# A change to a kernel

A Trainium2 kernel in raw Bass. Each change is traced through the code before it is run; then its result is given, and at the end why.

## The inputs

The reference program's inputs, by name, type and shape:

~~~text
x: float32 [1250, 768]
src: int32 [20000]
dst: int32 [20000]
edge_type_8: int32 [20000]
edge_weight: float32 [20000]
L0_gnn_W1: float32 [768, 2048]
L0_gnn_att_src1: float32 [4, 512]
L0_gnn_att_dst1: float32 [4, 512]
L0_gnn_b1: float32 [2048]
L0_gnn_W2: float32 [2048, 768]
L0_gnn_att_src2: float32 [1, 768]
L0_gnn_att_dst2: float32 [1, 768]
L0_gnn_b2: float32 [768]
L1_gnn_W1: float32 [8, 768, 768]
L1_gnn_root1: float32 [768, 768]
L1_gnn_b1: float32 [768]
L1_gnn_W2: float32 [8, 768, 768]
L1_gnn_root2: float32 [768, 768]
L1_gnn_b2: float32 [768]
L2_gnn_Wd: float32 [768, 24]
L2_gnn_bd: float32 [24]
L2_gnn_Wu: float32 [24, 768]
L2_gnn_bu: float32 [768]
L2_gnn_W1: float32 [768, 256]
L2_gnn_b1: float32 [256]
L2_gnn_W2: float32 [256, 768]
L2_gnn_b2: float32 [768]
L3_gnn_W: float32 [64, 64]
L3_gnn_attn_l: float32 [1, 12, 64]
L3_gnn_attn_r: float32 [1, 12, 64]
L3_gnn_W_res: float32 [64, 64]
~~~

## The kernel

This version passes the check below. Parts that the changes do not touch are left out, as marked.

~~~python
from contextlib import ExitStack
import concourse.bass as bass
from concourse import mybir
F32 = mybir.dt.float32
F32R = mybir.dt.float32r
BF16 = mybir.dt.bfloat16
F16 = mybir.dt.float16
I32 = mybir.dt.int32
ALU = mybir.AluOpType
ACT = mybir.ActivationFunctionType
AX_X = mybir.AxisListType.X
P = 125
# ... lines 13 to 16 left out
    def mark(self, ins):
        ins.then_inc(self.done, 1)
        self.k += 1
# ... lines 20 to 25 left out
        self.before = self.base + self.k
# ... lines 27 to 30 left out
def build(nc, a, out):
    N, D = a["x"].shape
    E, = a["src"].shape
    NT = N // P
    KD = D // 128
# ... lines 36 to 81 left out
    with ExitStack() as ctx:
# ... lines 83 to 88 left out
        bank = [ctx.enter_context(nc.psum_tensor(f"bank{i}", [128, 512], F32)) for i in range(8)]
# ... lines 90 to 123 left out
        def placed(name, at, *shape, dt=F32R):
# ... lines 125 to 135 left out
            return v.rearrange(f"p ({' '.join(names)}) -> p {' '.join(names)}", **dict(zip(names, shape)))
# ... lines 137 to 174 left out
        H_AT = [node, 2 * node]
        H_HI = 2 * node + NT * C0
        HT_AT = node + NT * C0 + 2 * C0
        SCORE_AT = H_HI + NT * C0
# ... lines 179 to 188 left out
        S_ROW = W2_SET[1] + 2 * W2C
# ... lines 190 to 196 left out
        def cut(at, *shape, dt=F32, parts=128):
# ... lines 198 to 206 left out
            if len(shape) > 1:
                v = v.rearrange(f"p ({' '.join(names)}) -> p {' '.join(names)}", **dict(zip(names, shape)))
            return v
        node_a = cut(0, NT, D, parts=P)
        node_b = cut(node, NT, D, parts=P)
        xT = cut(2 * node, KD, N)
        rest = fixed
        mask = cut(rest, NT, N, parts=P)
# ... lines 215 to 279 left out
        h_raw = [cut(o, NT, C0, parts=P) for o in H_AT]
# ... lines 281 to 286 left out
        mask_slot = [cut(S_ROW + N, N, parts=P), cut(SCORE_AT + 2 * N, N, parts=P)]
# ... lines 288 to 297 left out
        al3 = cut(rest + NT * N + node, 2, NT, H3, parts=P)
        at = rest + NT * N + node + 2 * NT * H3
        att3 = cut(at, KD, 2, 2)
        logit3 = cut(at + 4 * KD, KD, 2, 2)
# ... lines 302 to 335 left out
        mask_d = dram("mask_d", [N, N])
        own_mask_d = dram("own_mask_d", [N, N])
        h_d = dram("h_d", [H0, N, C0])
# ... lines 339 to 368 left out
        w3_cleared, w3_loaded, w3_turned, w3T_ready = sem("w3_cleared"), sem("w3_loaded"), sem("w3_turned"), sem("w3T_ready")
# ... lines 370 to 372 left out
        mask_stored, mask_loaded = [sem(f"mask_stored{i}") for i in range(2)], sem("mask_loaded")
# ... lines 374 to 379 left out
        bulk_loaded = sem("bulk_loaded")
# ... lines 381 to 387 left out
        group_taken, acc_loaded, acc_ready, x_saved = sem("group_taken"), sem("acc_loaded"), sem("acc_ready"), [sem(f"x_saved{i}") for i in range(2)]
        edge_ready, keys_ready, above_ready = sem("edge_ready"), sem("keys_ready"), sem("above_ready")
        sums_made, sums_taken, bins_ready = sem("sums_made"), sem("sums_taken"), sem("bins_ready")
        held_made, held_taken, first_ready = sem("held_made"), sem("held_taken"), sem("first_ready")
        rank_made, rank_taken = sem("rank_made"), sem("rank_taken")
        order_filled, order_placed, order_loaded = sem("order_filled"), sem("order_placed"), sem("order_loaded")
        pool_done = sem("pool_done")
        own_stored = [sem("own_stored_first"), sem("own_stored_rest")]
        weight_high, weight_low = sem("weight_high"), sem("weight_low")
        h_stored = [sem(f"h_stored{i}") for i in range(4)]
        h_loaded, feature_high, feature_low = sem("h_loaded"), sem("feature_high"), sem("feature_low")
        al_done, al_turned, al_ready = sem("al_done"), sem("al_turned"), sem("al_ready")
        mask_in, score_high, hT_high = [sem(f"mask_in{i}") for i in range(2)], sem("score_high"), sem("hT_high")
        dense_high, dense_low = sem("dense_high"), sem("dense_low")
        mm_made, mm_taken = sem("mm_made"), sem("mm_taken")
        sqrt_in, sqrt_done = sem("sqrt_in"), sem("sqrt_done")
# ... lines 404 to 409 stand in the diff
        def next_phase(eng):
            n = phases[eng] = phases.get(eng, 0) + 1
            eng.drain().then_inc(phase_end, 1)
            eng.wait_ge(phase_end, 5 * n)
        def arrive(eng):
            phases[eng] = phases.get(eng, 0) + 1
            eng.drain().then_inc(phase_end, 1)
        def unit(u):
            return u + 1 + PRE
        def piece(u, c):
            return 3 * u + c + 1 + 3 * PRE
        counts = {}
        def tick(name, by=1):
            counts[name] = counts.get(name, 0) + by
            return counts[name]
# ... lines 425 to 451 left out
        def dve_scale(dve, chain, t, to, tiles):
# ... lines 453 to 455 left out
            for d in tiles:
                dve.tensor_scalar(to[:, d], t[:, d], moments[:, d, 0:1], rstd[:, d:d + 1], op0=ALU.subtract, op1=ALU.mult).then_inc(ln_done, 1)
# ... lines 458 to 466 left out
        def dve_x_low(dve, c, k):
            dve.wait_ge(dense_high, c * KD + k + 1)
            dve.tensor_tensor(x0_lo[k][:, X_CUTS[c]], x0_raw[:, k, X_CUTS[c]], x0_hi[k][:, X_CUTS[c]].bitcast(F32), op=ALU.subtract).then_inc(dense_low, 1)
        def act_w1_high(act, h, k):
            act.wait_ge(w_in_loaded, 16 * (h + 1))
            if h >= 2:
                act.wait_ge(h_made, unit((h - 1) * NT - 1))
            act.copy(w1_hi[h % 2][:, k], w1_raw[h % 2][:, k]).then_inc(weight_high, 1)
        def dve_w1_low(dve, h, k):
            dve.wait_ge(weight_high, h * KD + k + 1)
            dve.tensor_tensor(w1_lo[h % 2][:, k], w1_raw[h % 2][:, k], w1_hi[h % 2][:, k].bitcast(F32), op=ALU.subtract).then_inc(weight_low, 1)
        def act_w2_high(act, h, k):
            act.wait_ge(w_out_loaded, 16 * (KC0 * h + 1))
            act.copy(w2_hi[h % 2][:, k], w2_raw[h % 2][:, k]).then_inc(weight_high, 1)
        def dve_w2_low(dve, h, k):
# ... lines 482 to 488 stand in the diff
        def dve_h_low(dve, h, t):
            dve.wait_ge(feature_high, h * NT + t + 1)
            dve.tensor_tensor(h_lo[h % 2][t], h_raw[h % 2][:, t], h_hi[t].bitcast(F32), op=ALU.subtract).then_inc(feature_low, 1)
        def pe_row_turn(pe, h, to):
            pe.transpose(to, al_s[:, h * NT:(h + 1) * NT], ident[0:P, 0:P]).then_inc(al_turned, 1)
        def act_row_turn(act, h, at):
            act.wait_ge(al_turned, h + 1)
            act.activation(alT[:, h % 2, 0:P], at, ACT.Copy, scale=-1.0).then_inc(al_ready, 1)
        def pe_s_row(pe, h, b0):
            pe.wait_ge(al_ready, h + 1)
            for t in range(NT):
                pe.matmul(bank[b0 + t // 4][0:P, (t % 4) * P:(t % 4 + 1) * P], ident[0:NT, t:t + 1].to_broadcast([NT, P]), alT[:, h % 2, 0:P],
                          start=True, stop=True).then_inc(s_spread, 1)
        def act_s_row(act, h, b0):
            if h:
                act.wait_ge(score_masked, unit(h * NT - 1))
            for c in range(3):
                ins = act_spread(act, h * NT, c, b0, s_row, s_row_low)
            ins.then_inc(s_row_ready, 1)
        def act_take_high(act, u):
            act.wait_ge(agg_made, unit(u - 2))
            for c, (t0, nt) in enumerate(PARTS):
                act.wait_ge(score_turned, piece(u, c))
                act.copy(tsc_hi[:, u % 2, t0:t0 + nt], bank[c][0:P, 0:nt * P].rearrange("p (t n) -> p t n", n=P)).then_inc(score_high, 1)
        def dve_take_low(dve, u):
            for c, (t0, nt) in enumerate(PARTS):
                dve.wait_ge(score_high, 3 * u + c + 1)
                dve.tensor_tensor(tsc_lo[:, u % 2, t0:t0 + nt], bank[c][0:P, 0:nt * P].rearrange("p (t n) -> p t n", n=P),
                                  tsc_hi[:, u % 2, t0:t0 + nt].bitcast(F32), op=ALU.subtract).then_inc(turned_taken, 1)
        def dve_mask(dve, chain, u):
# ... lines 519 to 525 stand in the diff
                pe.wait_ge(turned_taken, piece(u, c))
                for t in range(t0, t0 + nt):
                    if u % NT == 0:
                        if u < H0 * NT:
                            pe.wait_ge(feature_low, u + t + 1)
                        else:
                            pe.wait_ge(dense_low, 2 * KD + t + 1)
                    for b, hi, lo in zip(banks, high(t), low_part(t)):
                        w = hi.shape[-1]
                        for i, (x, y) in enumerate(((tsc_hi, hi), (tsc_hi, lo), (tsc_lo, hi))):
                            ins = pe.matmul(bank[b][0:P, 0:w], x[:, u % 2, t], y, start=(t == 0 and i == 0), stop=(t == NT - 1 and i == 2))
            ins.then_inc(agg_made, 1)
        def pe_hidden_turn(pe, u):
            pe.wait_ge(hidden_ready, unit(u))
            pe.wait_ge(hT_ready, unit(u - 1))
            for k in range(KC0):
# ... lines 542 to 563 left out
        def act_wide_high(act, t):
            act.wait_ge(part_taken, unit((H0 - 1) * NT + t))
            act.copy(wide_hi[t], node_a[:, t]).then_inc(dense_high, 1)
# ... lines 567 to 581 left out
        def dve_part(dve, u):
            d = u % NT
            dve.wait_ge(part_made, unit(u))
            for g in range(2):
                v = node_a[:, d, g * HD:(g + 1) * HD]
# ... lines 587 to 591 left out
        def dve_unit_mask(dve, chain, u, lag, d, sc, mask_row, srow, srow_low, ald, between=None):
# ... lines 593 to 613 left out
        def pe_unit_sum(pe, u, tsc, banks, feats):
            pe.wait_ge(agg_taken, unit(u - 2))
            for c, (t0, nt) in enumerate(PARTS):
                pe.wait_ge(turned_taken, piece(u, c))
                for t in range(t0, t0 + nt):
                    for b, f in zip(banks, feats(t)):
# ... lines 620 to 708 left out
        def make_tile(dve, k, before, free, dst, w, hi, lo):
# ... lines 710 to 713 left out
            dve.scalar_tensor_tensor(lo, gathered[:, k], w, hi.bitcast(F32), op0=ALU.mult, op1=ALU.subtract).then_inc(tile_ready, 1)
# ... lines 715 to 718 left out
        def add_group(dve, bank_at, d, taken, used):
# ... lines 720 to 722 left out
            for h in range(2):
                v = node_b[:, bass.ds(d, 1), h * HD:(h + 1) * HD].rearrange("p o c -> p (o c)")
# ... lines 725 to 760 left out
        def pe_tile(pe, k, at, hi, lo, first, last):
            for i, rows in enumerate((hi, lo)):
# ... lines 763 to 797 left out
                with pe.Fori(runs[d], runs[d + 1]) as j:
                    for k in range(GT):
                        pe.wait_ge(tile_ready, (j + past) * GT + (HB * GT + k + 1))
                        pe_tile(pe, k, SUM_BANKS[d % 3], hi_slot[k], lo_slot[k], False, False)
                for h in range(2):
                    ins = pe.matmul(bank[SUM_BANKS[d % 3] + h][0:P, 0:HD], zeros[0:1, 0:P], zeros[0:1, 0:HD], start=False, stop=True)
                ins.then_inc(sum_made, 1)
                if d + 2 < NT:
                    if d:
                        pe.wait_ge(sum_taken, c * NT + d)
                    for h in range(2):
                        pe_root_half(pe, d + 2, h)
                between(d)
        block = ctx.enter_context(nc.Block())
        @block.sync
# ... lines 813 to 825 stand in the diff
                sp.dma_start(w1_raw[h % 2], W1[:, :, h * C0:(h + 1) * C0]).then_inc(w_in_loaded, 16)
            def load_att(h):
                for i, v in enumerate((a["L0_gnn_att_src1"], a["L0_gnn_att_dst1"])):
                    sp.dma_start(att_rows[h % 2][:, i], spread(v[h, :], P)).then_inc(att_loaded, 16)
            def load_b1(h):
                sp.dma_start(b1_row, spread(a["L0_gnn_b1"][h * C0:(h + 1) * C0], P)).then_inc(b1_loaded, 16)
# ... lines 832 to 842 stand in the diff
                sp.wait_ge(weight_taken, 12 * (d + 1))
                sp.dma_start(wadj_d[d], wt[:, d % 2].rearrange("p s c -> p (s c)")).then_inc(wadj_stored[d % 2], 16)
            sp.wait_ge(inv_ready, 1)
            for i in range(4):
                w = min(WIN, P - WIN * i)
                sp.dma_start(inv_d.rearrange("(d n r) o -> n d (r o)", n=P, r=R)[WIN * i:WIN * i + w],
                             inv_count[0:w].rearrange("p (d i) r -> p d i r", i=4)[:, :, i]).then_inc(inv_stored, 16)
            for i in range(2):
                sp.wait_ge(wadj_stored[i], 16 * NT // 2)
            load_w1(1)
            next_phase(sp)
            load_att(1)
            for q in range(H0 * NT):
                h, n = divmod(q, NT)
                sp.wait_ge(h_ready, q + 1)
# ... lines 858 to 918 left out
            for d in range(NT):
                sp.wait_ge(ln_done, d + 1)
                sp.dma_start(x_d[d * P:(d + 1) * P, :], node_b[:, d]).then_inc(x_saved[d % 2], 16)
# ... lines 922 to 929 left out
            next_phase(sp)
            for v, t in ((wd, a["L2_gnn_Wd"].rearrange("(k p) c -> p k c", p=128)), (wu, a["L2_gnn_Wu"]),
                         (bd_col, a["L2_gnn_bd"].rearrange("(p o) -> p o", o=1)), (bu_row, spread(a["L2_gnn_bu"], P)),
                         (gw1, a["L2_gnn_W1"].rearrange("(k p) c -> p k c", p=128)), (gb1_row, spread(a["L2_gnn_b1"], P))):
                sp.dma_start(v, t).then_inc(bulk_loaded, 16)
            sp.dma_start(wadj.rearrange("p d s c -> p d (s c)"), wadj_d.rearrange("d p c -> p d c")).then_inc(wadj_loaded, 16)
            next_phase(sp)
            sp.dma_start(gw2, a["L2_gnn_W2"].rearrange("(k p) c -> p k c", p=128)).then_inc(bulk_loaded, 16)
            sp.dma_start(gb2_row, spread(a["L2_gnn_b2"], P)).then_inc(bulk_loaded, 16)
            sp.wait_ge(w3_cleared, 2)
            for i, v in enumerate((a["L3_gnn_attn_l"], a["L3_gnn_attn_r"])):
                for q in range(2):
                    sp.dma_start(att3[q * C3:(q + 1) * C3, :, i, q], v[0].rearrange("(k q) c -> q c k", q=2)[q],
                                 allow_slow_non_contiguous=True).then_inc(w3_loaded, 16)
            for i, w in enumerate((a["L3_gnn_W"], a["L3_gnn_W_res"])):
# ... lines 945 to 958 stand in the diff
            pool.memset(ones[:], 1.0).then_inc(consts, 1)
            pool.memset(zeros[:], 0.0).then_inc(consts, 1)
            pool.memset(minus_one[:], -1.0).then_inc(consts, 1)
            pool.memset(far[:], ABSENT).then_inc(consts, 1)
            pool.memset(tri, 0.0).then_inc(consts, 1)
            pool.iota(starts.rearrange("p (d i) -> p d i", i=4), pattern=[[P, NT + 1], [WIN, 4]], base=0, channel_multiplier=0,
                      allow_small_or_imprecise_dtypes=True).then_inc(consts, 1)
            pool.wait_ge(consts, 7)
            pool.tensor_copy(bounds[:, 0, 0:NW], starts[:, 0:NW]).then_inc(consts, 1)
            pool.tensor_copy(bounds[:, 1, 0:NW], starts[:, 1:NW + 1]).then_inc(consts, 1)
            pool.affine_select(out=ident[:], in_=ident[:], compare_op=ALU.not_equal, fill=1.0, base=0,
                               pattern=[[-1, 128]], channel_multiplier=1).then_inc(consts, 1)
            pool.affine_select(out=tri[:, 0:NW], in_=tri[:, 0:NW], compare_op=ALU.is_ge, fill=1.0, base=-1,
                               pattern=[[-1, NW]], channel_multiplier=1).then_inc(consts, 1)
            pool.iota(iota_row[:], pattern=[[1, N + 4]], base=0, channel_multiplier=0, allow_small_or_imprecise_dtypes=True).then_inc(consts, 1)
# ... lines 974 to 1024 left out
            for d in range(NT):
                pool.wait_ge(ln_taken, d + 1)
                pool.dma_start(mask_d[d * P:(d + 1) * P, :], mask[:, d]).then_inc(mask_stored[d % 2], 16)
                for e in range(max(d - 1, 0), NT if d == NT - 1 else d):
                    pool.wait_ge(own_ready, e + 1)
                    pool.dma_start(own_mask_d[e * P:(e + 1) * P, :], mask[:, e]).then_inc(own_stored[0 if e < 7 else 1], 16)
# ... lines 1031 to 1059 left out
            pool.memset(node_a, 0.0).then_inc(acc_cleared, 1)
# ... lines 1061 to 1101 left out
            for c in range(2):
                b = a[f"L1_gnn_b{c + 1}"]
                if c:
# ... lines 1105 to 1107 left out
                    pool.dma_start(node_b, x_d.rearrange("(n p) d -> p n d", p=P)).then_inc(acc_loaded, 16)
                if c == 0:
                    runs = tile_runs(mybir.EngineType.Pool)
                    for i in range(2):
                        pool.wait_ge(x_saved[i], 16 * NT // 2)
                    pool.wait_ge(row_turned, 2 * NT)
                    pool.wait_ge(order_loaded, 16)
                    for d in range(NT):
                        pool.dma_start(node_b[:, d], spread(b, P)).then_inc(acc_loaded, 16)
# ... lines 1117 to 1132 left out
        def _(act):
# ... lines 1134 to 1137 left out
            def act_logs(d):
# ... lines 1139 to 1141 left out
                act.activation(ln_row, mask[:, d], ACT.Relu, bias=minus_one[0:P, 0:1]).then_inc(ln_shifted, 1)
# ... lines 1143 to 1145 left out
                act.activation(mask[:, d], mask[:, d], ACT.Relu, scale=-ABSENT, bias=far[0:P, 0:1]).then_inc(far_marked, 1)
# ... lines 1147 to 1150 left out
            for w in range(NW + 3):
# ... lines 1152 to 1164 left out
                if w >= 4 and i < 3:
                    t0, nt = PARTS[i]
                    act.wait_ge(tile_turned, 3 * (d - 1) + i + 1)
                    act.copy(mask[:, d - 1, t0 * P:(t0 + nt) * P], bank[6][0:P, 0:nt * P]).then_inc(tile_taken, 1)
# ... lines 1169 to 1191 left out
            for q in range(H0 * NT):
# ... lines 1193 to 1199 left out
                act.dma_start(h_d[h][n * P:(n + 1) * P, :], h_stage[:, q % 4]).then_inc(h_stored[q % 4], 16)
# ... lines 1201 to 1220 left out
            def load_next(h, s):
# ... lines 1222 to 1227 left out
                if 2 <= s < 2 + NT // 2:
                    for t in (2 * s - 4, 2 * s - 3):
                        act.dma_start(h_raw[h % 2][:, t], h_d[h][t * P:(t + 1) * P, :]).then_inc(h_loaded, 16)
# ... lines 1231 to 1294 left out
            for c in range(2):
# ... lines 1296 to 1332 left out
                        for p in range(2 * (q - LAG) + HR if q >= LAG else 0, min(2 * (q - LAG) + HR + 2, 2 * HIDE)):
                            hidden_act(act, p, past)
                if c == 0:
                    act.wait_ge(w_ready, unit(R * 2))
                    act.dma_start(w_raw[:, 0], half_of(a["L1_gnn_W2"][0], 0)).then_inc(raw_loaded[0], 16)
                def turn_high(e):
                    for b, (k, nk) in enumerate(TURNS):
                        act.wait_ge(row_turned, 2 * NT + 2 * e + b + 1)
                        act.activation(xT_hi[:, k:k + nk, e * P:(e + 1) * P], bank[4 + b][:, 0:nk * P].rearrange("p (k n) -> p k n", k=nk), ACT.Relu).then_inc(turned_high, 1)
                def between_act(d):
                    if c == 0:
                        for e in range(max(d - 2, 0), NT if d == NT - 1 else d - 1):
                            turn_high(e)
                sum_act(act, c, runs, between_act)
                if c == 1:
# ... lines 1348 to 1354 stand in the diff
            act_turn(act, "turn_act", xT, KD)
            act.wait_ge(wadj_loaded, 16)
            for d in range(ADJ[0][1]):
                act.copy(adj_hi[d], wadj[:, d].rearrange("p t c -> p (t c)")).then_inc(dense_high, 1)
            for n in range(NT):
                act.wait_ge(mm_taken, NT + n + 1)
                act.copy(own_hi[0][:, n], xs[:, n]).then_inc(feature_high, 1)
            for d in range(ADJ[0][1], NT):
                act.copy(adj_hi[d], wadj[:, d].rearrange("p t c -> p (t c)")).then_inc(dense_high, 1)
            for d in range(NT):
                act.wait_ge(sum_taken, 2 * NT + d + 1)
                act.copy(own_hi[1][:, d], agg1[:, d]).then_inc(feature_high, 1)
            next_phase(act)
# ... lines 1368 to 1375 stand in the diff
            act.copy(w3T.rearrange("p a b -> p (a b)"), bank[6][:, 0:256]).then_inc(w3T_ready, 1)
            for n in range(NT):
                for g in range(3):
                    q = 3 * n + g
                    act.wait_ge(f_made, q + 1)
                    act.copy(res3[:, n, g * 256:(g + 1) * 256].rearrange("p (c f) -> p c f", c=2),
                             bank[q % 6][0:P, :].rearrange("p (c i f) -> p c i f", c=2, i=2)[:, :, 1]).then_inc(r_taken, 1)
            next_phase(act)
            for c in range(3):
                ins = act_spread(act, V3, c, 5, s_row3[:, 0], s_low3[:, 0])
            ins.then_inc(s_row_ready, 1)
            def act_3(u, k):
                if k + 2 >= 0:
                    act_unit_exp(act, u + (k + 2), k + 2, score3[:, (k + 2) % 4])
                if k + 1 >= 0:
# ... lines 1391 to 1393 left out
                    u = i * PAIR + V3
                    if k + 2 < PAIR or not last:
                        act_3(u, k)
                    elif k + 1 < PAIR:
                        act_unit_take(act, u + (k + 1), turned3[:, (k + 1) % 2])
                    if last and k == PAIR - 3:
                        act_sqrt(act, "sqrt_act", rstd[:, 0:ENDS])
                    q, d = k // NT + 1, k % NT
                    if 3 <= d < 6 and (q == 1 or not last):
                        ins = act_spread(act, u + q * NT, d - 3, 5, s_row3[:, q % 2], s_low3[:, q % 2])
                        if d == 5:
                            ins.then_inc(s_row_ready, 1)
            for k in (-2, -1):
                act_3(V3, k)
            with act.Fori(0, H3 // 2 - 1) as i:
# ... lines 1409 to 1417 stand in the diff
                pe.sem_inc(s, PRE)
            pe.sem_inc(score_turned, 3 * PRE)
            for s in hot_used:
                pe.sem_inc(s, 1)
            pe.wait_ge(consts, 12)
            for i in range(2):
                pe.matmul(bank[6][0:NB, i:i + 1], bounds[:, i], ones[0:1, 0:1], start=True, stop=True)
            pe.wait_ge(diag_ready, 1)
            for i in range(4):
                w = 128 if i % 2 == 0 else ROWS1
                o = 256 * (i // 2) + 128 * (i % 2)
                ins = pe.matmul(bank[7][0:NB, o:o + w], ones[:, 0:NB], diags[:, i, 0:w], start=True, stop=True)
            ins.then_inc(spans_spread, 1)
            pe.wait_ge(reach_ready, 1)
            pe.matmul(bank[6][0:1, 16:16 + NW], reach[:, 4:5], tri, start=True, stop=True)
            pe.matmul(bank[6][0:1, 80:80 + NB], reach[:, 2:3], ident[0:NB, 0:NB], start=True, stop=True).then_inc(table_made, 1)
            for i in range(4):
                pe.matmul(bank[i][:, 0:128], rows[:, i, 0, :], ident[:], start=True, stop=True)
# ... lines 1436 to 1442 stand in the diff
            for w in range(NW + 3):
                d, i = w // 4, w % 4
                if w < NW:
                    if i == 0:
                        first = end if w else 0
                        ends, shifts = window_runs(mybir.EngineType.PE, d)
                    else:
                        first = end
                    end, shift = ends[i], shifts[i]
                    acc = bank[3 * (w % 2):3 * (w % 2) + 3]
                    own = bank[7][:, w * FC:(w + 1) * FC]
                    if w >= 2:
                        pe.wait_ge(count_taken, 3 * (w - 1))
                        pe.wait_ge(weight_taken, 3 * (w - 1))
                    for b in acc:
# ... lines 1458 to 1575 left out
            def turn_first(e):
                pe.wait_ge(ln_done, e + 1)
# ... lines 1578 to 1581 left out
                for b, (k0, nk) in zip(FIRST_BANKS, TURNS):
                    for k in range(nk):
                        ins = pe.transpose(bank[b][:, k * P:(k + 1) * P], node_b[:, e, (k0 + k) * 128:(k0 + k + 1) * 128], ident[0:P, 0:P])
                    ins.then_inc(row_turned, 1)
            turn_first(0)
            for c in range(2):
# ... lines 1588 to 1620 left out
                    product(q % NT, q // NT % 2)
                    if 0 <= q - LAG < HIDE:
                        hidden_pe(pe, c, q - LAG, past, groups)
                def turn_row(e):
                    pe.wait_ge(sum_taken, e + 1)
                    pe.wait_ge(turned_low, 2 * NT + 2 * e)
                    for b, (k0, nk) in enumerate(TURNS):
                        for k in range(nk):
                            ins = pe.transpose(bank[4 + b][:, k * P:(k + 1) * P], node_b[:, e, (k0 + k) * 128:(k0 + k + 1) * 128], ident[0:P, 0:P])
                        ins.then_inc(row_turned, 1)
                def between_pe(d):
                    if c == 0:
                        for e in range(max(d - 1, 0), NT if d == NT - 1 else d):
                            turn_row(e)
                sum_pe(pe, c, runs, between_pe)
# ... lines 1636 to 1642 stand in the diff
                for k in range(KD):
                    ins = pe.matmul(bank[6][0:BOT, 0:nt * P], wd[:, k], xT[:, k, t0 * P:(t0 + nt) * P], start=(k == 0), stop=(k == KD - 1))
                ins.then_inc(t_made, 1)
            pe.wait_ge(t_taken, 3)
            for n in range(NT):
                if n >= 2:
                    pe.wait_ge(mm_taken, n - 1)
                for h in range(2):
                    ins = pe.matmul(bank[2 * (n % 2) + h][0:P, 0:HD], tT[:, n * P:(n + 1) * P], wu[:, h * HD:(h + 1) * HD], start=True, stop=True)
                ins.then_inc(mm_made, 1)
            pe.wait_ge(mm_taken, NT)
            pe_turn(pe, "turn_pe", node_a, KD)
            pe.wait_ge(piece_taken, counts["turn_pe"])
            for n in range(NT):
                if n >= 2:
                    pe.wait_ge(mm_taken, NT + n - 1)
                for k in range(KD):
                    ins = pe.matmul(bank[6 + n % 2][0:P, 0:G2], xT[:, k, n * P:(n + 1) * P], gw1[:, k], start=(k == 0), stop=(k == KD - 1))
                ins.then_inc(mm_made, 1)
            for c in range(2):
                for d in range(NT):
                    q = c * NT + d
                    if q >= 4:
                        pe.wait_ge(sum_taken, 2 * NT + q - 3)
                    if c == 0:
                        pe.wait_ge(dense_low, 2 * KD + NT + d + 1)
                    for t in range(NT):
                        if d == 0:
                            pe.wait_ge(feature_low, (H0 + c) * NT + t + 1)
                        v = slice(t * CT, t * CT + P)
                        for i, (w, own) in enumerate(((adj_hi[d], own_hi[c]), (adj_lo[d], own_hi[c]), (adj_hi[d], own_lo[c]))):
                            ins = pe.matmul(bank[q % 4][0:P, 0:G2], w[:, v], own[:, t], start=(t == 0 and i == 0), stop=(t == NT - 1 and i == 2))
                    ins.then_inc(sum_made, 1)
# ... lines 1676 to 1682 stand in the diff
                for h in range(2):
                    for k in range(KG2):
                        ins = pe.matmul(bank[2 * (n % 2) + h][0:P, 0:HD], zT[:, k, n * P:(n + 1) * P], gw2[:, k, h * HD:(h + 1) * HD],
                                        start=(k == 0), stop=(k == KG2 - 1))
                ins.then_inc(mm_made, 1)
            next_phase(pe)
            pe_turn(pe, "turn_pe", node_b, KD)
            pe.wait_ge(w3_loaded, 16 * 8)
            for i in range(2):
                pe.transpose(bank[6][:, i * 128:(i + 1) * 128], w3[:, i], ident[:])
            pe.matmul(bank[7][:, 0:4 * KD], w3[:, 0], att3.rearrange("p k i q -> p (k i q)"), start=True, stop=True).then_inc(w3_turned, 1)
# ... lines 1694 to 1711 stand in the diff
            for t in range(NT):
                pe_spread(pe, V3 + t, t, 5, s_diag3[:, t % 4])
            pe_unit_turn(pe, V3, score3[:, 0])
            def pe_pair(i, last):
                for k in range(PAIR):
                    u, q, d = i * PAIR + V3, k // NT, k % NT
                    if k + 1 < PAIR or not last:
                        pe_unit_turn(pe, u + (k + 1), score3[:, (k + 1) % 4])
                    h = i * 2 + q
                    pe_unit_sum(pe, u + k, turned3[:, k % 2], [3 + k % 2], lambda t: [node_a[:, t, bass.ds(h * C3, C3)]])
                    if d < NT // 2 and (q == 0 or not last):
                        if d == 0:
                            pe.wait_ge(s_row_ready, h + (H0 + 2))
                        for t in (2 * d, 2 * d + 1):
                            pe_spread(pe, u + ((q + 1) * NT + t), t, 5, s_diag3[:, ((q + 1) * NT + t) % 4])
# ... lines 1727 to 1730 left out
        def _(dve):
# ... lines 1732 to 1795 left out
            def count_own(d):
# ... lines 1797 to 1799 left out
                dve.tensor_tensor(own_far[:, d % 2], mask[:, d, d * P:(d + 1) * P], ident[0:P, 0:P], op=ALU.add).then_inc(own_counted, 1)
            def finish_own(d):
                dve.wait_ge(mask_stored[d % 2], 16 * (d // 2 + 1))
                dve.wait_ge(ln_out, 2 * (d + 1))
                dve.tensor_tensor(mask[:, d, d * P:(d + 1) * P], own_far[:, d % 2], own_ln[:, d % 2], op=ALU.subtract).then_inc(own_ready, 1)
            def take_log(d):
                dve.wait_ge(far_marked, d + 1)
                dve.tensor_tensor(mask[:, d], mask[:, d], ln_row, op=ALU.subtract).then_inc(ln_taken, 1)
# ... lines 1808 to 1897 left out
            def wide_low_part(t):
                dve.wait_ge(dense_high, 2 * KD + t + 1)
                dve.tensor_tensor(wide_lo[t], node_a[:, t], wide_hi[t].bitcast(F32), op=ALU.subtract).then_inc(dense_low, 1)
            def wide_logits(d):
# ... lines 1902 to 1904 left out
                for i, al in ((1, al_d), (0, al_s)):
                    chain(dve.tensor_tensor_reduce(out=wide_out, in0=node_a[:, d], in1=wide_rows[:, i], scale=1.0, scalar=0.0,
# ... lines 1907 to 1955 left out
            def leave_b(u, d):
                r = dve_unit_rden(dve, chain, u, u)
                for g in range(2):
                    v = slice(g * HD, (g + 1) * HD)
                    ins = dve.scalar_tensor_tensor(node_b[:, d, v], bank[3 + 2 * (u % 2) + g][0:P, 0:HD], r, b2_row[:, v], op0=ALU.mult, op1=ALU.add)
# ... lines 1961 to 1965 left out
            def add_x(d):
                dve.wait_ge(x_loaded[d % 2], 16 * (d // 2 + 1))
                dve.tensor_tensor(node_b[:, d], node_b[:, d], x_slot[:, d % 2], op=ALU.add).then_inc(x_used, 1)
                dve.wait_ge(x_used, d + 1)
                dve_stats(dve, chain, node_b, d)
# ... lines 1971 to 1979 left out
            for s in range(NT + 1):
# ... lines 1981 to 1984 left out
                if s == NT - 1:
                    dve_scale(dve, chain, node_b, node_b, range(NT - 2))
# ... lines 1987 to 2008 left out
            dve_scale(dve, chain, node_b, node_b, range(NT - 2, NT))
            for e in range(2, NT):
                first_low(e)
            for c in range(2):
# ... lines 2013 to 2026 left out
                else:
                    dve.wait_ge(bias_loaded, 16)
                    dve.wait_ge(acc_loaded, 16 * (NT + 1))
                    for d in range(NT):
                        chain.mark(dve.tensor_tensor(node_b[:, d], node_b[:, d], bias_row, op=ALU.add))
# ... lines 2032 to 2059 left out
                def take(d):
                    for g in range(2):
                        v = node_b[:, d, g * HD:(g + 1) * HD]
# ... lines 2063 to 2069 left out
                                                 op0=ALU.max, op1=ALU.subtract).then_inc(turned_low, 1)
                def between_dve(d):
                    if c == 0 and d >= 2:
                        turn_low(d - 2)
                    if c == 1 and d >= 1:
                        dve.wait_ge(sum_taken, NT + d)
                        dve_stats(dve, chain, node_b, d - 1)
                sum_dve(dve, c, runs, last_split, take, between_dve)
                if c == 0:
                    dve.wait_ge(root_made, NT)
                    split(R + 1, 0)
                    for e in (NT - 2, NT - 1):
                        turn_low(e)
                if c == 1:
                    dve.wait_ge(sum_taken, 2 * NT)
# ... lines 2085 to 2091 stand in the diff
                    v = slice(g * HD, (g + 1) * HD)
                    chain.mark(dve.tensor_tensor(node_a[:, n, v], bank[2 * (n % 2) + g][0:P, 0:HD], bu_row[:, v], op=ALU.add))
                chain.wait()
                dve.tensor_tensor(node_a[:, n], node_a[:, n], node_b[:, n], op=ALU.add).then_inc(mm_taken, 1)
            dve.wait_ge(dinv_loaded, 16)
            def adjacency_low(d):
                dve.wait_ge(dense_high, 2 * KD + NT + d + 1)
                dve.tensor_tensor(adj_lo[d], wadj[:, d].rearrange("p t c -> p (t c)"), adj_hi[d].bitcast(F32), op=ALU.subtract).then_inc(dense_low, 1)
            def row_low_part(c, n, own):
                dve.wait_ge(feature_high, (H0 + c) * NT + n + 1)
                dve.tensor_tensor(own_lo[c][:, n], own[:, n], own_hi[c][:, n].bitcast(F32), op=ALU.subtract).then_inc(feature_low, 1)
            for n in range(NT):
                dve.wait_ge(mm_made, NT + n + 1)
                dve.tensor_scalar(xs[:, n], bank[6 + n % 2][0:P, 0:G2], dinv[:, n:n + 1], None, op0=ALU.mult).then_inc(mm_taken, 1)
                if n < ADJ[0][1]:
# ... lines 2107 to 2109 left out
            row_low_part(0, NT - 1, xs)
            for d in range(ADJ[0][1], NT):
                adjacency_low(d)
            def with_own(v, c, d):
                dve.wait_ge(sum_made, (2 + c) * NT + d + 1)
                chain(dve.tensor_tensor(v, bank[(c * NT + d) % 4][0:P, 0:G2], own_hi[c][:, d].bitcast(F32), op=ALU.add))
                chain(dve.tensor_tensor(v, v, own_lo[c][:, d].bitcast(F32), op=ALU.add))
            for d in range(NT):
                with_own(agg1[:, d], 0, d)
                chain(dve.scalar_tensor_tensor(agg1[:, d], agg1[:, d], dinv[:, d:d + 1], gb1_row, op0=ALU.mult, op1=ALU.add))
                dve.tensor_scalar(agg1[:, d], agg1[:, d], 0.0, dinv[:, d:d + 1], op0=ALU.max, op1=ALU.mult).then_inc(sum_taken, 1)
                if d:
                    row_low_part(1, d - 1, agg1)
            row_low_part(1, NT - 1, agg1)
            for d in range(NT):
# ... lines 2125 to 2131 stand in the diff
                    v = slice(g * HD, (g + 1) * HD)
                    chain.mark(dve.tensor_tensor(node_a[:, n, v], bank[2 * (n % 2) + g][0:P, 0:HD], gb2_row[:, v], op=ALU.add))
                chain.wait()
                dve.tensor_tensor(node_b[:, n], node_b[:, n], node_a[:, n], op=ALU.add).then_inc(mm_taken, 1)
                dve.wait_ge(mm_taken, 2 * NT + n + 1)
# ... lines 2137 to 2146 stand in the diff
                    dve.wait_ge(f_made, q + 1)
# ... lines 2148 to 2155 stand in the diff
            def mask_3(v, m, h, between=None):
                d = m % NT
                if d == 0:
                    dve.wait_ge(s_row_ready, h + (H0 + 2))
                q = (m // NT) % 2
                dve_unit_mask(dve, chain, v, 4, m, score3[:, m % 4], mask[:, d], s_row3[:, q], s_low3[:, q],
                              al3[:, 1, d, bass.ds(h, 1)], between)
            def rden_3(v, k):
                dve.wait_ge(weight_made, unit(v))
                r = rden[:, k % 4:k % 4 + 1]
                chain.mark(dve.tensor_scalar(r, den[:, k % 4:k % 4 + 1], TINY, None, op0=ALU.max))
                return lambda: chain.mark(dve.reciprocal(r, r))
            for t in range(NT):
                diag_3(V3 + t, t, 0, t)
            mask_3(V3, 0, 0)
            mask_3(V3 + 1, 1, 0)
            mask_3(V3 + 2, 2, 0, lambda: rden_3(V3, 0))
            def dve_pair(i, last):
                for k in range(PAIR):
# ... lines 2175 to 2193 left out
                    if last and q:
                        dve.wait_ge(agg_taken, unit(u + k))
                        chain(dve.scalar_tensor_tensor(node_b[:, d], res3[:, d], 0.0, node_b[:, d], op0=ALU.max, op1=ALU.add))
                        dve_stats(dve, chain, node_b, d)
                        if d == ENDS - 1:
                            dve_moments(dve, chain, range(ENDS))
                        if d == ENDS:
                            dve_scale(dve, chain, node_b, node_b, range(ENDS))
# ... lines 2202 to 2207 left out
            dve_scale(dve, chain, node_b, node_b, range(ENDS, NT))
# ... lines 2209 to 2227 left out
~~~

## The check

Each version is built for the chip and then run in the instruction-level simulator with its race detector on. The run must end, and the outputs must be finite and agree with the reference within bounds. A version can fail by a data race, a semaphore race, a deadlock, NaN or inf, wrong values, a read of memory that it has not written, or a refusal by the build. The simulator fills memory that was never written with NaN and refuses most reads of bytes that still belong to an earlier tile.

## Change 1, to the kernel above

~~~diff
--- before.py
+++ after.py
@@ -404,6 +404,7 @@
         ln_done = sem("ln_done")
         def spread(v, n):
             return v.partition_broadcast(n)
+        ROWS = ((0, P - P % 15), (P - P % 15, P))
         def settle(eng):
             eng.sem_inc(gate, 1)
         phases = {}
@@ -482,7 +483,7 @@
             dve.wait_ge(weight_high, H0 * KD + h * KC0 + k + 1)
             dve.tensor_tensor(w2_lo[h % 2][:, k], w2_raw[h % 2][:, k], w2_hi[h % 2][:, k].bitcast(F32), op=ALU.subtract).then_inc(weight_low, 1)
         def act_h_high(act, h, t):
-            act.wait_ge(h_loaded, 16 * (NT * h + 1))
+            act.wait_ge(h_loaded, 16 * (NT * h + 2))
             if h:
                 act.wait_ge(agg_made, unit(h * NT - 1))
             act.copy(h_hi[t], h_raw[h % 2][:, t]).then_inc(feature_high, 1)
@@ -519,7 +520,7 @@
             h, d = divmod(u, NT)
             if d == 0:
                 dve.wait_ge(s_row_ready, h + 1)
-            dve.wait_ge(mask_in[u % 2], 16 * (u // 2 + 1))
+            dve.wait_ge(mask_in[u % 2], 32 * (u // 2 + 1))
             dve_unit_mask(dve, chain, u, 2, u, score[:, u % 2], mask_slot[u % 2], s_row, s_row_low, al_d[:, u:u + 1])
         def pe_sum(pe, u, banks, high, low_part):
             for c, (t0, nt) in enumerate(PARTS):
@@ -813,13 +814,14 @@
         def _(sp):
             for s in y_stored:
                 sp.sem_inc(s, 16)
-            sp.dma_start(node_a, a["x"].rearrange("(n p) d -> p n d", p=P)).then_inc(bulk_loaded, 16)
             sp.wait_ge(rows_ready, 1)
             for i, v in enumerate([a["dst"], a["src"], a["edge_type_8"], a["edge_weight"]]):
                 to = raw[:, i] if i < 3 else rows[:, i]
                 sp.dma_start(to[0:128, 0, :], v[0:128 * 128].rearrange("(t e) -> t e", e=128)).then_inc(loaded, 16)
                 sp.dma_start(to[0:FULL - 128, 1, :], v[128 * 128:FULL * 128].rearrange("(t e) -> t e", e=128)).then_inc(loaded, 16)
                 sp.dma_start(to[FULL - 128:FULL - 127, 1, 0:TAIL], v[FULL * 128:E].rearrange("(t e) -> t e", e=TAIL)).then_inc(loaded, 16)
+            for lo, hi in ROWS:
+                sp.dma_start(node_a[lo:hi], a["x"].rearrange("(n p) d -> p n d", p=P)[lo:hi]).then_inc(bulk_loaded, 16)
             W1 = a["L0_gnn_W1"].rearrange("(k p) c -> p k c", p=128)
             W2 = a["L0_gnn_W2"].rearrange("(h k p) c -> h p k c", h=H0, p=128)
             def load_w1(h):
@@ -832,11 +834,13 @@
             def load_w2(h):
                 sp.dma_start(w2_raw[h % 2], W2[h]).then_inc(w_out_loaded, 16)
             def load_h(h):
-                sp.dma_start(h_raw[h % 2], h_d[h].rearrange("(n p) c -> p n c", p=P)).then_inc(h_loaded, 16)
+                for lo, hi in ROWS:
+                    sp.dma_start(h_raw[h % 2][lo:hi], h_d[h].rearrange("(n p) c -> p n c", p=P)[lo:hi]).then_inc(h_loaded, 16)
             def load_mask(u):
                 if u >= 2:
                     sp.wait_ge(score_masked, unit(u - 2))
-                sp.dma_start(mask_slot[u % 2], own_mask_d[u % NT * P:(u % NT + 1) * P, :]).then_inc(mask_in[u % 2], 16)
+                for lo, hi in ROWS:
+                    sp.dma_start(mask_slot[u % 2][lo:hi], own_mask_d[u % NT * P + lo:u % NT * P + hi, :]).then_inc(mask_in[u % 2], 16)
             load_w1(0)
             load_att(0)
             for d in range(NT):
@@ -945,14 +949,15 @@
                 for q in range(2):
                     sp.dma_start(w3[q * C3:(q + 1) * C3, i, q * C3:(q + 1) * C3], w).then_inc(w3_loaded, 16)
             next_phase(sp)
-            for d in range(0, NT, 2):
-                sp.dma_start(mask[:, d], mask_d[d * P:(d + 1) * P, :]).then_inc(mask_loaded, 16)
+            for lo, hi in ROWS:
+                sp.dma_start(mask[lo:hi], mask_d.rearrange("(n p) s -> p n s", p=P)[lo:hi]).then_inc(mask_loaded, 16)
             next_phase(sp)
             for d in range(NT):
                 sp.wait_ge(ln_done, 3 * NT + d + 1)
-                sp.dma_start(out[d * P:d * P + P // 2, :], node_b[0:P // 2, d]).then_inc(x_saved[0], 16)
-            for i in range(2):
-                sp.wait_ge(x_saved[i], 16 * NT // 2 + 16 * NT)
+                for (lo, hi), stored in zip(ROWS, x_saved):
+                    sp.dma_start(out[d * P + lo:d * P + hi, :], node_b[lo:hi, d]).then_inc(stored, 16)
+            for stored in x_saved:
+                sp.wait_ge(stored, 16 * NT // 2 + 16 * NT)
         @block.gpsimd
         def _(pool):
             pool.memset(ident[:], 0.0).then_inc(consts, 1)
@@ -1348,7 +1353,7 @@
                     act_sqrt(act, "sqrt_act", rstd[:])
             next_phase(act)
             act_turn(act, "turn_act", xT, KD)
-            act.wait_ge(bulk_loaded, 16 * 7)
+            act.wait_ge(bulk_loaded, 16 * 8)
             for c, (t0, nt) in enumerate(PARTS):
                 act.wait_ge(t_made, c + 1)
                 act.activation(tT[:, t0 * P:(t0 + nt) * P], bank[6][0:BOT, 0:nt * P], ACT.Relu, bias=bd_col).then_inc(t_taken, 1)
@@ -1368,8 +1373,6 @@
             act_turn(act, "turn_act", zT, KG2)
             act_sqrt(act, "sqrt_act", rstd[:])
             next_phase(act)
-            for d in range(1, NT, 2):
-                act.dma_start(mask[:, d], mask_d[d * P:(d + 1) * P, :]).then_inc(mask_loaded, 16)
             act_turn(act, "turn_act", xT, KD)
             act.wait_ge(w3_turned, 1)
             act.copy(logit3.rearrange("p k i q -> p (k i q)"), bank[7][:, 0:4 * KD]).then_inc(w3T_ready, 1)
@@ -1409,9 +1412,6 @@
                 act_pair(i, False)
             act_pair(H3 // 2 - 1, True)
             act_sqrt(act, "sqrt_act", rstd[:, ENDS:NT])
-            for d in range(NT):
-                act.wait_ge(ln_done, 3 * NT + d + 1)
-                act.dma_start(out[d * P + P // 2:(d + 1) * P, :], node_b[P // 2:P, d]).then_inc(x_saved[1], 16)
         @block.tensor
         def _(pe):
             for s in (s_spread, agg_made, h_made, part_made, prod_made, hidden_turned):
@@ -1436,7 +1436,7 @@
                 ins = pe.matmul(bank[i][:, 128:ET], rows[0:ROWS1, i, 1, :], ident[0:ROWS1, 0:ROWS1], start=True, stop=True)
             ins.then_inc(edges_turned, 1)
             pe.wait_ge(edges_taken, 1)
-            pe.wait_ge(bulk_loaded, 16)
+            pe.wait_ge(bulk_loaded, 16 * 2)
             pe_turn(pe, "turn_pe", node_a, KD)
             pe.wait_ge(piece_taken, counts["turn_pe"])
             pe.wait_ge(table_ready, 1)
@@ -1636,7 +1636,7 @@
             next_phase(pe)
             pe_turn(pe, "turn_pe", node_b, KD)
             pe.wait_ge(piece_taken, counts["turn_pe"])
-            pe.wait_ge(bulk_loaded, 16 * 7)
+            pe.wait_ge(bulk_loaded, 16 * 8)
             for c, (t0, nt) in enumerate(PARTS):
                 if c:
                     pe.wait_ge(t_taken, c)
@@ -1676,7 +1676,7 @@
             next_phase(pe)
             pe_turn(pe, "turn_pe", agg2, KG2)
             pe.wait_ge(piece_taken, counts["turn_pe"])
-            pe.wait_ge(bulk_loaded, 16 * 9)
+            pe.wait_ge(bulk_loaded, 16 * 10)
             for n in range(NT):
                 if n >= 2:
                     pe.wait_ge(mm_taken, 2 * NT + n - 1)
@@ -1694,18 +1694,16 @@
             pe.wait_ge(w3T_ready, 2)
             pe.wait_ge(piece_taken, counts["turn_pe"])
             for n in range(NT):
-                for k in range(KD):
-                    ins = pe.matmul(bank[7][0:P, 4 * (n * KD + k):4 * (n * KD + k + 1)], xT[:, k, n * P:(n + 1) * P],
-                                    logit3[:, k].rearrange("p i q -> p (i q)"), start=True, stop=True)
-            ins.then_inc(w3_turned, 1)
-            for n in range(NT):
                 for g in range(3):
                     q = 3 * n + g
                     if q >= 6:
                         pe.wait_ge(f_taken, q - 5)
                         pe.wait_ge(r_taken, q - 5)
                     for c in range(2):
-                        ins = pe.matmul(bank[q % 6][0:P, c * 256:(c + 1) * 256], xT[:, 2 * g + c, n * P:(n + 1) * P],
+                        k = 2 * g + c
+                        pe.matmul(bank[7][0:P, 4 * (n * KD + k):4 * (n * KD + k + 1)], xT[:, k, n * P:(n + 1) * P],
+                                  logit3[:, k].rearrange("p i q -> p (i q)"), start=True, stop=True)
+                        ins = pe.matmul(bank[q % 6][0:P, c * 256:(c + 1) * 256], xT[:, k, n * P:(n + 1) * P],
                                         w3T.rearrange("p a b -> p (a b)"), start=True, stop=True)
                     ins.then_inc(f_made, 1)
             next_phase(pe)
@@ -2085,7 +2083,7 @@
                     dve_stats(dve, chain, node_b, NT - 1)
                     dve_norm(dve, chain, node_b, node_b)
             next_phase(dve)
-            dve.wait_ge(bulk_loaded, 16 * 7)
+            dve.wait_ge(bulk_loaded, 16 * 8)
             for n in range(NT):
                 dve.wait_ge(mm_made, n + 1)
                 for g in range(2):
@@ -2125,7 +2123,7 @@
                 with_own(agg2[:, d], 1, d)
                 dve.tensor_scalar(agg2[:, d], agg2[:, d], dinv[:, d:d + 1], None, op0=ALU.mult).then_inc(sum_taken, 1)
             next_phase(dve)
-            dve.wait_ge(bulk_loaded, 16 * 9)
+            dve.wait_ge(bulk_loaded, 16 * 10)
             for n in range(NT):
                 dve.wait_ge(mm_made, 2 * NT + n + 1)
                 for g in range(2):
@@ -2137,10 +2135,6 @@
                 dve_stats(dve, chain, node_b, n)
             dve_norm(dve, chain, node_b, node_b)
             next_phase(dve)
-            dve.wait_ge(w3_turned, 2)
-            for i in range(2):
-                chain.mark(dve.tensor_copy(al3[:, i].rearrange("p n (k q) -> p n k q", q=2),
-                                           bank[7][0:P, 0:4 * KD * NT].rearrange("p (n k i q) -> p n k i q", n=NT, k=KD, i=2)[:, :, :, i]))
             for n in range(NT):
                 for g in range(3):
                     q = 3 * n + g
@@ -2148,8 +2142,11 @@
                     dve.wait_ge(r_taken, q + 1)
                     dve.tensor_copy(node_a[:, n, g * 256:(g + 1) * 256].rearrange("p (c f) -> p c f", c=2),
                                     bank[q % 6][0:P, :].rearrange("p (c i f) -> p c i f", c=2, i=2)[:, :, 0]).then_inc(f_taken, 1)
+            for i in range(2):
+                chain.mark(dve.tensor_copy(al3[:, i].rearrange("p n (k q) -> p n k q", q=2),
+                                           bank[7][0:P, 0:4 * KD * NT].rearrange("p (n k i q) -> p n k i q", n=NT, k=KD, i=2)[:, :, :, i]))
             next_phase(dve)
-            dve.wait_ge(mask_loaded, 16 * NT)
+            dve.wait_ge(mask_loaded, 32)
             chain(dve.tensor_scalar(al3[:, 1], al3[:, 1], SLOPE - 1.0, None, op0=ALU.mult))
             def diag_3(v, k, h, t):
                 dve_diag(dve, v, 4, s_diag3[:, k % 4], al3[:, 0, t, bass.ds(h, 1)])
~~~

### Trace

**Step 1. The diff, hunk by hunk.**
- `ROWS = ((0, P - P % 15), (P - P % 15, P))`: 125 % 15 = 5, giving (0,120) and (120,125).
- `act_h_high`: wait on `h_loaded` goes from `16 * (NT*h + 1)` to `16 * (NT*h + 2)`.
- `dve_mask`: wait on `mask_in` goes from 16 to 32 per use.
- SP: the load of `node_a` moves behind `rows_ready` and the edge loads, and becomes two DMAs.
- `load_h`, `load_mask`: two DMAs each.
- SP loads all of `mask` in two DMAs; ACT's odd-tile loads go; DVE waits for 32.
- SP stores all of `out`; ACT's half goes.
- `bulk_loaded` waits: 1, 7, 9 become 2, 8, 10 (times 16), on PE, ACT and DVE.
- PE: the logit matmuls into bank 7 enter the `f_made` loop; the second `w3_turned` increment goes.
- DVE: the wait `w3_turned` >= 2 goes, and the two `al3` copies move behind the `f_made` loop.

**Step 2. Do the row slices cover everything?** 0..119 and 120..124 are 125 rows, disjoint. Only DMAs use the slices, so start partition 120 meets no compute-engine operand. SBUF side and DRAM side have equal shapes: `node_a[lo:hi]` is [120 or 5, NT, D], as is the sliced `x`. For the own mask, the DRAM rows are `u % NT * P + lo` to `+ hi`, 120 or 5 rows of N. Dim 0 remains the partition on the SBUF side. Every last dim is contiguous, so descriptor counts are small.

**Step 3. `node_a` load moved.** Can its reader run early? PE does `pe.wait_ge(bulk_loaded, 16 * 2)` before `pe_turn(pe, "turn_pe", node_a, KD)`. Only the two x DMAs increment `bulk_loaded` before the later phase, so 32 needs both in full. The Trainium skill's DMA page says that only the complete sum of a shared semaphore means all data has landed; 32 is that sum. Can the move hang? SP waits `rows_ready`, which it already waited for before the edge loads. PE had to pass `edges_taken` first, which depends on those same loads. No wait on `bulk_loaded` is printed ahead of it. Closed.

**Step 4. Later `bulk_loaded` counts.** The later phase adds six DMAs: `wd`, `wu`, `bd_col`, `bu_row`, `gw1`, `gb1_row`. 2 + 6 = 8, matching `16 * 8` on ACT, PE and DVE. Then `gw2` and `gb2_row` make 10, matching `16 * 10` on PE and DVE. They are issued after `next_phase(sp)`, and readers of the 8 on PE, ACT and DVE have to arrive at that phase first, so these cannot fill the 128. Closed.

**Step 5. `h_loaded`.** For h = 0 the old count 1 shows one `load_h`; for h = 1 the old count NT + 1 is that one plus NT tiles from ACT's `load_next` (`2 <= s < 2 + NT // 2`, two tiles each). Now `load_h(0)` adds 32: h = 0 waits 32, h = 1 waits 16(NT+2), h = 2 waits 16(2NT+2). Each is the full sum. Would `load_h` on a second head break this? The old constants would then have been unreachable or early, since they count NT per later head. The call site is left out. The increments of head 1 come from ACT's queue; where they stand relative to head 0's waits is also left out, and the diff does not alter it.

**Step 6. `mask_in`.** u = 0: slot 0 gets 2 x 16 = 32, wait 32 * 1. u = 1: slot 1, likewise. u = 2: slot 0 reaches 64, wait 32 * 2. In general use number u//2 + 1. Can DMAs of u + 2 help to fill the wait of u? `load_mask(u+2)` waits `score_masked` >= unit(u), an increment made after DVE has passed its wait for u. So no mixing. That same wait protects the slot before both row pieces are written.

**Step 7. `mask` reload.** Does SP load in the phase in which ACT did? SP: phase, bulk, phase, `gw2` and w3, phase, mask. ACT: phase, `xT` turn, phase, `zT` turn, phase, old mask loads. The same barrier precedes both. Target bytes are all NT tiles as before. `mask_d` is complete: `finish_own` on DVE waits `mask_stored[d % 2]` for each d, and barriers follow. Increments: 2 x 16 = 32, with ACT's gone; DVE waits 32 before `mask_3`. `mask_d.rearrange("(n p) s -> p n s", p=P)` puts row n*P+p at [p, n], equal to the old `mask[:, d]` mapping.

**Step 8. Output.** For each d SP waits `ln_done` >= 3NT + d + 1, then stores rows 0..119 on `x_saved[0]` and 120..124 on `x_saved[1]`. Together they cover `out[d*P:(d+1)*P]`. Earlier, `x_d` saves gave each semaphore 16*NT/2. Final totals 16*NT//2 + 16*NT on both, as waited by `for stored in x_saved`. ACT's removed waits guarded only its own DMAs.

**Step 9. PE loop.** PE first passes `w3T_ready` >= 2, so ACT has read `bank[7][:, 0:4*KD]` into `logit3` and `bank[6]` into `w3T` before bank 7 is overwritten. With k = 2g + c: g = 0 gives k 0,1; g = 1 gives 2,3; g = 2 gives 4,5. `node_a[:, n, g*256:(g+1)*256]` and HD halves fit D = 768, KD = 6, so all k are covered. The columns 4(nK+k) are the old ones. Does interleaving spoil accumulation? Every matmul has start and stop true and is complete by itself; a start clears written bits, not data, per the Trainium skill's PSUM page. Bank 7 is apart from banks 0 to 5. The waits `f_taken`, `r_taken` for q >= 6 still precede the first write of bank q % 6; the logit matmul behind them only comes later. No cycle: DVE and ACT need only `f_made` for q.

**Step 10. DVE's removed wait.** What now orders the `al3` copies behind the logits? The last `f_made` wait is for 3NT, incremented by the final matmul of n = NT-1, g = 2, c = 1, after every logit matmul. The skill states that matmuls complete in program order, so all 4*KD*NT columns are written. PE then writes no PSUM until the phase barrier, which DVE joins by drain after its copies; bank 7 has no collision there.
Is `al3` visible to the following `tensor_scalar(al3[:, 1], ...)`? Between them `next_phase(dve)` drains, increments and waits `phase_end`; the drain waits for idle. Closed.
Did the old wait on `w3_turned` 2 also guard `node_a`? DVE's first write there is behind `f_made` >= 1, and older uses lie behind the barrier.

**Step 11. Weighing.** The riskiest access is DVE's read of bank 7 without its own semaphore; the wait `dve.wait_ge(f_made, q + 1)` at its last trip closes it. Counts agree everywhere printed. The residue is an unseen waiter on `h_loaded`, `mask_in` or `bulk_loaded`. The version is expected to pass.

Verdict before the run: it passes the check (chance of passing: 91 in 100).

### Result

The version passed the check. It also gave the right result on a Trainium2 chip.

## Why change 1 passed

A near version failed with a semaphore race:

~~~text
SemaphoreRace: Activation (I-4024) waits for semaphore $239 h_loaded >= 16, which can be met by SP (I-155) (incremented it to 16) and also by SP (I-156) (incremented it to 32): on hardware the wait may pass after either.
~~~

From that version to this one:

~~~diff
--- before.py
+++ after.py
@@ -484,5 +484,5 @@
             dve.tensor_tensor(w2_lo[h % 2][:, k], w2_raw[h % 2][:, k], w2_hi[h % 2][:, k].bitcast(F32), op=ALU.subtract).then_inc(weight_low, 1)
         def act_h_high(act, h, t):
-            act.wait_ge(h_loaded, 16 * (NT * h + 1))
+            act.wait_ge(h_loaded, 16 * (NT * h + 2))
             if h:
                 act.wait_ge(agg_made, unit(h * NT - 1))
~~~

The split load of `h_raw` is where this change could most easily have broken. `load_h` now issues one DMA per entry of `ROWS`, rows 0 to 119 and rows 120 to 124, and each adds 16 to `h_loaded`. `act_h_high` then reads `h_raw[h % 2][:, t]` across all 125 rows.

For h = 0 the wait is now `16 * (NT * h + 2)`, that is 32, which needs both DMAs in full. The near version kept `16 * (NT * h + 1)`, that is 16. Its message names SP I-155 and I-156, which took the semaphore to 16 and to 32, as two increments that can each meet Activation's wait. These are likely the two row pieces. A copy released after one of them could read rows that have not landed.

The Trainium skill's DMA page states the rule: DMAs issued one after another are not ordered in completion, and with two in flight on one semaphore only the full sum proves that both have landed. The message adds that a wait which either of two increments can meet may, on hardware, pass after either. At 32 no single piece, and no mixture short of both, is enough.

`load_mask` is split the same way. Its wait is `32 * (u // 2 + 1)`, and `score_masked` holds back the next use of the slot.

The trace in hindsight. The forecast was right. Step 5 decided it: 2 x 16 = 32 for h = 0, and 16(NT + 2) for h = 1, counts the near version's message bears out for the first head. Step 6 did the same for `mask_in`: 32 on first use of a slot, 64 on the second. One reason in step 9 was incomplete: it says that DVE and ACT need only `f_made` for q, but DVE also waits `r_taken` >= q + 1 before its copy. ACT makes that increment after waiting on `f_made` alone, so there is still no cycle.

Step 5 rested on left-out lines for the call site of `load_h` and for where `load_next` runs against head 0's waits. Step 3 relied on unseen lines for what `edges_taken` depends on and for other `bulk_loaded` increments. The pass settles these doubts for the simulator, and the chip gave the right result in its own run. The second head's wait left at its old value was not run by itself.

To carry over. When one DMA is split into several on the same semaphore, recount every wait on that semaphore so that it needs the full sum of all the pieces, and check that no later DMA can help to fill it.
